# A change to a kernel

A Trainium2 kernel in Tile. Each change is traced through the code before it is run; then its result is given, and at the end why.

## The inputs

From the reference program:

~~~python
kernel_name = 'mk_decoder_preln_d1_seqx_r4_2af991'
~~~

The reference program's inputs, by name, type and shape:

~~~text
x: float32 [4, 512, 512]
ctx_2048: float32 [4, 64, 512]
L0_attn_Wq: float32 [2048, 512]
L0_attn_Wk: float32 [2048, 512]
L0_attn_Wv: float32 [2048, 512]
L0_attn_Wa: float32 [16, 512]
L0_attn_Wb: float32 [16, 512]
L0_attn_Wg: float32 [2048, 512]
L0_attn_Wo: float32 [512, 2048]
L0_attn_cw_q: float32 [2048, 4]
L0_attn_cb_q: float32 [2048]
L0_attn_cw_k: float32 [2048, 4]
L0_attn_cb_k: float32 [2048]
L0_attn_cw_v: float32 [2048, 4]
L0_attn_cb_v: float32 [2048]
L0_attn_A_log: float32 [16]
L0_attn_dt_bias: float32 [16]
L0_attn_norm_w: float32 [2048]
L0_xattn_Wq: float32 [512, 512]
L0_xattn_bq: float32 [512]
L0_xattn_Wkv: float32 [512, 1024]
L0_xattn_bkv: float32 [1024]
L0_xattn_Wp: float32 [512, 512]
L0_xattn_bp: float32 [512]
L0_ffn_ln1_w: float32 [512]
L0_ffn_ln2_w: float32 [512]
L0_ffn_wq: float32 [512, 2048]
L0_ffn_wk: float32 [512, 512]
L0_ffn_wv: float32 [512, 512]
L0_ffn_wo: float32 [2048, 512]
L0_ffn_qnorm_w: float32 [2048]
L0_ffn_knorm_w: float32 [512]
L0_ffn_router_w: float32 [512, 8]
L0_ffn_router_bias: float32 [8]
L0_ffn_wg: float32 [8, 512, 256]
L0_ffn_wu: float32 [8, 512, 256]
L0_ffn_wd: float32 [8, 256, 512]
~~~

## The kernel

This version passes the check below. Parts that the changes do not touch are left out, as marked.

~~~python
import itertools
from contextlib import ExitStack
import numpy as np
import concourse.bass as bass
import concourse.tile as tile
from concourse import mybir
from concourse._compat import with_exitstack
F32 = mybir.dt.float32
BF16 = mybir.dt.bfloat16
AF = mybir.ActivationFunctionType
ALU = mybir.AluOpType
AX = mybir.AxisListType
PSUM = bass.MemoryType.PSUM
DRAM = bass.MemoryType.DRAM
P = 128
B, S, D = 4, 512, 512
NT = B * S // P
# ... lines 18 to 21 left out
NHG = H1 // HG
# ... lines 23 to 26 left out
LN255 = float(np.log(255.0))
H3, KV3, RD = 16, 4, 64
NE, NI = 8, 256
# ... lines 30 to 32 left out
C_ID, C_CAUSAL, C_ROPE, C_RANK, C_BEFORE, C_ONES, C_LIST, N_TAB = 0, 1, 2, 6, 7, 8, 9, 12
def _tables():
# ... lines 35 to 43 left out
    t[:, C_CAUSAL] = np.where(c <= r, 0.0, MASKED)
# ... lines 45 to 49 left out
    t[:, C_RANK, :NE] = np.arange(NE, 0, -1)
    t[:, C_RANK, NE : 2 * NE] = np.arange(NE) * B * S
# ... lines 52 to 55 left out
    n = NE * (B * S + P) // P
    rows = np.zeros((P, n, 2), np.float32)
    rows[:, :, 0] = B * S + (np.arange(P * n) % P).reshape(P, n)
    t[:, C_LIST:].reshape(P, -1)[:, : 2 * n] = rows.reshape(P, 2 * n)
    return ta, t
def row(ap, shape):
    return ap.partition_broadcast(shape[0])
@with_exitstack
def decoder(ctx: ExitStack, tc: tile.TileContext, a: dict, out: bass.AP):
# ... lines 65 to 70 left out
    ident = tab[:, C_ID, :]
    ident_i = const.tile([P, P], BF16, name="ident_i")
    nc.vector.tensor_copy(ident_i, ident)
# ... lines 74 to 76 left out
    def over(ap, n):
        return ap.unsqueeze(1).to_broadcast([P, n, ap.shape[1]])
    def along(ap, n):
        return ap.unsqueeze(2).to_broadcast([P, ap.shape[1], n])
    def rsqrt(dst, src, pool, add=0.0, mul=1.0):
        n = src.shape[1]
# ... lines 83 to 85 left out
    def layernorm(dst, src, pool):
        n = src.shape[1]
# ... lines 88 to 91 left out
            nc.vector.bn_aggr(mv[:, i, :], st)
        rs = pool.tile([P, 4], F32, name="ln_rs")
        rsqrt(rs[:, :n], mv[:, :n, 1], pool, add=1e-5)
        yield
        for i in range(n):
            nc.vector.tensor_scalar(dst[:, i, :], src[:, i, :], mv[:, i, 0:1], rs[:, i : i + 1], ALU.subtract, ALU.mult)
# ... lines 98 to 104 stand in the diff
        for n, stream in enumerate(streams):
            stream = list(stream)
            todo.append([stream[0][0], n, 0, stream])
        while todo:
            t = min(todo, key=lambda t: t[:2])
            _, length, g, kind = t[3][0]
            try:
                next(g)
                t[0] += length / steps[kind]
                t[2] += 1
            except StopIteration:
                steps[kind] = max(t[2], 1)
# ... lines 117 to 129 left out
    def within(g, turn):
        while turn and next(g, g) is not g:
            yield
    def turns(*gs):
        gs = [(g, n) for g, n in gs if g is not None]
        while gs:
            left = []
            for g, n in gs:
                if all(next(g, gs) is not gs for _ in range(n)):
                    left.append((g, n))
            gs = left
            yield
    dram = ctx.enter_context(tc.tile_pool(name="dram", bufs=1, space=DRAM))
    def rows(pool, n, src, w):
        t = pool.tile([P, w], F32, name=n, bufs=1)
        nc.sync.dma_start(t, row(a[src], [P, w]))
        return t
    def transposed(src, pool, name, bufs=2):
        kind, eye = (F32, ident) if src.dtype == F32 else (BF16, ident_i)
        tp = p_b.tile([P, KD, P], kind, name="pb")
        for kd in range(KD):
            nc.tensor.transpose(tp[:, kd, :], src[:, kd * P : (kd + 1) * P], eye)
        t = pool.tile([P, KD, P], kind, name=name, bufs=bufs)
        nc.scalar.copy(t, tp)
        return t
    def levels(dst, src, s, n, width, pool, by=1.0):
        r = pool.tile([P, H2], F32, name="fq_r", bufs=1)
        v = src.rearrange("p (n w) -> p n w", n=n)
        nc.vector.tensor_reduce(s, v, AX.X, ALU.max, apply_absolute_value=True)
# ... lines 159 to 162 left out
        nc.vector.tensor_tensor(v, v, along(r[:, :n], width), ALU.mult)
        nc.vector.tensor_scalar(src, src, MAGIC, MAGIC, ALU.add, ALU.subtract)
        nc.vector.tensor_scalar(dst, src, 127.0, -127.0, ALU.min, ALU.max)
    x1d, x2d, x3d = (dram.tile([NT, P, D], F32, name=n) for n in ("x1d", "x2d", "x3d"))
    x_kT_d, x_val_d = dram.tile([P, 3, KD, M], BF16, name="x_kT_d"), dram.tile([P, 2, D], BF16, name="x_val_d")
    x_q_d = dram.tile([NT, P, KD, P], BF16, name="x_q_d")
    ao = ctx.enter_context(tc.tile_pool(name="a_o", bufs=2))
    top = ctx.enter_context(ExitStack())
    hTs, x2s, xis, fronts = {}, {}, {}, {}
    def front(i):
        xi = xis.pop(i, None)
        if xi is None:
# ... lines 175 to 179 left out
        yield from layernorm(xn.unsqueeze(1), xi.unsqueeze(1), wx)
# ... lines 181 to 183 left out
        pq = p_b.tile([P, D], F32, name="pb")
# ... lines 185 to 191 left out
        levels(qi, q, step, H2, HD2, wx, float(1.0 / np.sqrt(np.float32(HD2))))
# ... lines 193 to 202 left out
        for r in range(4):
            q = x_q_d[i, r * HD2 : (r + 1) * HD2].unsqueeze(0).to_broadcast([3, HD2, KD, P])
# ... lines 205 to 207 left out
    def back(i):
        qT, step = fronts.pop(i)
        aT = wx.tile([P, KD, P], F32, name="xT")
        ssum = wz.tile([P, KD, 4], F32, name="ssum")
        def scores(g0, r0, out):
            ps = [p_b.tile([P, 2, M], F32, name="pb") for _ in range(2)]
# ... lines 214 to 218 left out
            for r in range(2):
                nc.vector.tensor_reduce(nm[:, r, :], ps[r], AX.X, ALU.max, negate=True)
# ... lines 221 to 230 left out
            nc.vector.tensor_scalar(ei.rearrange("p r g m -> p (r g m)"), e.rearrange("p n m -> p (n m)"), MAGIC, MAGIC, ALU.add, ALU.subtract)
            out.append(ei)
            yield
        def turned(e, out):
            tp = p_b.tile([P, 2, 2, 2, P], BF16, name="pb")
# ... lines 236 to 241 left out
            out.append(eT)
            yield
        def weighted(g0, eTs):
            both_ = wz.tile([P, 2, 2, P], F32, name="x_by", bufs=1)
            wide, by = both_[:, 0], both_[:, 1]
            part = ssum[:, g0 : g0 + 2, :].rearrange("p g r -> p (g r)")
            nc.vector.reciprocal(part, part)
            nc.vector.tensor_copy(wide.rearrange("p g (r d) -> p (g r) d", r=4), along(part, HD2))
            ts = p_b.tile([P, 2, P], F32, name="pb")
            for g in range(2):
                nc.tensor.transpose(ts[:, g, :], wide[:, g, :], ident)
            nc.scalar.copy(by, ts)
            pa = p_b.tile([P, 2, P], F32, name="pb")
# ... lines 255 to 262 left out
        for u in range(5):
            if i == 0 and u < KD:
                nc.gpsimd.tensor_scalar(wpj[:, u, :], wpj[:, u, :], x_sv[:, u : u + 1], None, ALU.mult)
            if u == 3:
                x2 = wz.tile([P, D], F32, name="x2", bufs=2)
                nc.sync.dma_start(x2, x1d[i])
            if u < 4:
                yield from scores(u // 2 * 2, u % 2 * 2, es)
            if u > 0:
                yield from turned(es.pop(0), eTs)
# ... lines 273 to 275 left out
        pw = p_b.tile([P, D], F32, name="pb")
        for kd in range(KD):
            nc.tensor.matmul(pw, aT[:, kd, :], wpj[:, kd, :], start=kd == 0, stop=kd == KD - 1)
        nc.vector.tensor_tensor(x2, pw, x2, ALU.add)
        nc.gpsimd.tensor_tensor(x2, x2, bp, ALU.add)
        nc.gpsimd.dma_start(x2d[i], x2)
        x2s[i] = x2
    def cross(i):
        return chain(front(i + 1), back(i)) if i + 1 < NT else back(i)
    with ExitStack() as st:
        keep = st.enter_context(tc.tile_pool(name="a_keep", bufs=1))
        seq = st.enter_context(tc.tile_pool(name="a_seq", bufs=2))
        live = [None, st.enter_context(tc.tile_pool(name="a_live1", bufs=2))]
        w2 = st.enter_context(tc.tile_pool(name="a_2", bufs=2))
        small = st.enter_context(tc.tile_pool(name="a_small", bufs=4))
        second = st.enter_context(ExitStack())
        live[0] = second.enter_context(tc.tile_pool(name="a_live0", bufs=4))
        def lasting(m, name, of, shape):
            own = m % of == (B * NHG - 1) % of
            return live[own].tile(shape, F32, name=name, bufs=HG * (1 if own else of - 1))
# ... lines 296 to 298 left out
        p_b = st.enter_context(tc.tile_pool(name="a_pb", bufs=4, space=PSUM))
# ... lines 300 to 316 left out
        CH = 129 * P
# ... lines 318 to 323 left out
        def clear():
            zero = ao.tile([P, S], F32, name="og", bufs=2)[:, 0 : CH // P]
# ... lines 326 to 344 left out
        def behind(engine):
# ... lines 346 to 349 left out
        def prologue(b):
            x = []
            def load(c):
# ... lines 353 to 375 left out
                tp = p_b.tile([P, KD, P], F32, name="pb")
# ... lines 377 to 383 left out
            parts = p_b.tile([P, S], F32, name="pb")
# ... lines 385 to 389 left out
            pab = p_b.tile([P, TB, 32], F32, name="pb")
# ... lines 391 to 415 left out
            pg = p_b.tile([P, 3, H1 * TB], F32, name="pb")
# ... lines 417 to 438 left out
            tp = p_b.tile([H1 * TB, 2, P], F32, name="pb")
# ... lines 440 to 459 left out
            pj = p_b.tile([P, S], F32, name="pb")
# ... lines 461 to 477 left out
        keys, pairs = {}, {}
        def stage1(m):
# ... lines 480 to 482 left out
            def rows(n):
# ... lines 484 to 497 left out
                tp = p_b.tile([P, TB, P], F32, name="pb")
# ... lines 499 to 522 left out
            for p in range(HG):
                scale(em[p], em[p], ee, p)
                pk = p_b.tile([P, TB, P], F32, name="pb")
# ... lines 526 to 528 left out
                at = lasting(m, "at", 2, [P, TB, P])
# ... lines 530 to 537 left out
                pq = p_b.tile([P, TB, P], F32, name="pb")
# ... lines 539 to 566 left out
            pss = p_b.tile([P, HG, P], F32, name="pb")
# ... lines 568 to 582 left out
        def load_blocks(m, ats):
            nb = GRP * NB
            A, T, W = (t[m % 2 * nb : (m % 2 + 1) * nb] for t in elim)
# ... lines 586 to 608 left out
            x = w2.tile([P, HG * TB, P], F32, name="X", bufs=2)
# ... lines 610 to 634 left out
                tp = p_b.tile([P, TB, P], F32, name="pb")
# ... lines 636 to 661 left out
        def stage3(m):
# ... lines 663 to 670 left out
            py = p_b.tile([P, TB, 32], F32, name="pb")
# ... lines 672 to 679 left out
            px = p_b.tile([P, TB, 96], F32, name="pb")
# ... lines 681 to 691 left out
            py = p_b.tile([P, TB, 64], F32, name="pb")
# ... lines 693 to 700 left out
            px = p_b.tile([P, TB, 64], F32, name="pb")
# ... lines 702 to 712 left out
            for c in range(TB):
# ... lines 714 to 736 left out
                for p in range(HG):
                    h = hg * HG + p
                    if c < TB - 1:
                        pn = p_s.tile([P, P], F32, name="ps")
                        nc.tensor.matmul(pn, kd_[p][:, c, :], us[p], start=True, stop=True)
                        s_ = small.tile([P, P], F32, name="state", bufs=4)
# ... lines 743 to 757 left out
                sums[b] = ao.tile([P, S], F32, name="acc", bufs=1)
# ... lines 759 to 772 left out
        def output(m):
            b, hg = divmod(m, NHG)
            og = outs.pop(m)
            wot = ao.tile([P, HG, D], F32, name="wot", bufs=2)
            nc.sync.dma_start(wot, a["a_wo"][hg])
            xs = []
            def load(c):
                xs.append(ao.tile([P, D], F32, name="x_in", bufs=2))
                (nc.gpsimd if m == NP - 1 else nc.sync).dma_start(xs[c], x_t[:, b * TB + c, :])
            if hg == NHG - 1:
                load(0)
                load(1)
            for c in range(TB):
                pw = p_b.tile([P, D], F32, name="pb")
# ... lines 787 to 794 left out
            if hg == NHG - 1:
                yield from idle(2)
                pq = p_b.tile([P, TB], F32, name="pb")
# ... lines 798 to 803 left out
                for c in range(TB):
# ... lines 805 to 807 left out
                    nc.vector.scalar_tensor_tensor(xr, xr, rs[:, c : c + 1], xs[c], ALU.mult, ALU.add)
                    if c + 2 < TB:
                        load(c + 2)
                    (nc.gpsimd if m == NP - 1 else nc.sync).dma_start(x1d[b * TB + c], xr)
                    yield
        def prepare():
# ... lines 814 to 825 left out
            nc.sync.dma_start(bk, row(a["b_bk"], [P, D]))
# ... lines 827 to 830 left out
            for kt in range(2):
                tp = p_b.tile([P, KD, P], F32, name="pb")
                for kd in range(KD):
                    nc.tensor.transpose(tp[:, kd, :], ctx_[kt][:, kd * P : (kd + 1) * P], ident)
                nc.scalar.copy(ctxT[kt], tp)
                yield
            for kt in range(2):
                pk = p_b.tile([P, D], F32, name="pb")
# ... lines 839 to 846 left out
                nc.gpsimd.tensor_tensor(kv_, kv_, along(step, HD2), ALU.mult)
                yield
                tp = p_b.tile([P, KD, P], F32, name="pb")
                for kd in range(KD):
                    nc.tensor.transpose(tp[:, kd, :], k[:, kd * P : (kd + 1) * P], ident)
# ... lines 852 to 854 left out
                nc.vector.tensor_tensor(t, chunks(tp), pieces[:, 0, :], ALU.subtract)
                yield
                nc.vector.tensor_copy(pieces[:, 1, :], t)
                nc.vector.tensor_tensor(low, t, pieces[:, 1, :], ALU.subtract)
# ... lines 859 to 861 left out
            for c in range(KD):
                pv = p_b.tile([P, 2, P], F32, name="pb")
# ... lines 864 to 866 left out
                both_ = temp()
                v, vi = both_[:, 0:M], both_[:, M:].bitcast(BF16)[:, 0:M]
# ... lines 869 to 872 left out
                tp = p_b.tile([P, 2, P], BF16, name="pb")
# ... lines 874 to 891 left out
        run(turns((stage2_inverse(0), 2), (chain(pair0, turns((stage1(1), 2), (stage2_values(0), 1))), 1), (prepare(), 1)))
        begun[1] = stage2_inverse(1)
        for m in range(NP):
            rest, turn = [], [0]
            if m == NP - 2:
# ... lines 897 to 900 left out
                bq = rows(x_keep, "bq", "b_bq", D)
                wx = top.enter_context(tc.tile_pool(name="b_x", bufs=2, side="right", reuse_waits="tile"))
                fronts_of = chain(idle(2), front(0), front(1))
                rest.append((within(fronts_of, turn), 1))
            if m == NP - 1:
# ... lines 906 to 913 left out
                bp = rows(v_keep, "bp", "b_bp", D)
                x_val = v_keep.tile([P, 2, D], BF16, name="x_val")
                nc.sync.dma_start(x_val, x_val_d)
                wz = top.enter_context(tc.tile_pool(name="b_v", bufs=2, side="right", reuse_waits="tile"))
                seam = chain(turns((fronts_of, 1), (chain(idle(3), back(0)), 1)), cross(1))
                rest.append((within(seam, turn), 2))
            if m + 2 < NP:
                if (m + 2) % NHG == 0:
                    assert (m + 2) // NHG in seqs
                rest.append((stage1(m + 2), 2))
            if m + 1 < NP:
                rest.append((stage2_values(m + 1), 1))
                rest.append((inversions(m, turn), 2))
            if (m + 4) % NHG == 0 and (m + 4) // NHG < B:
                coming = prologue((m + 4) // NHG)
                rest.append((within(coming, turn), 1))
            elif (m + 3) % NHG == 0 and (m + 3) // NHG < B:
                rest.append((coming, 1))
            if m:
                rest.append((chain(idle(1), output(m - 1)), 1))
            rest = turns(*rest)
            for _ in stage3(m):
                next(rest, None)
            turn.clear()
            run(rest)
    CAP = B * S
    LISTS = NE * CAP + NE * P
# ... lines 941 to 947 stand in the diff
        p_b = st.enter_context(tc.tile_pool(name="b_pb", bufs=6, space=PSUM, reuse_waits="tile"))
        p_1 = st.enter_context(tc.tile_pool(name="b_p1", bufs=1, space=PSUM, reuse_waits="tile"))
        wa = st.enter_context(tc.tile_pool(name="b_a", bufs=2, reuse_waits="tile"))
        mid = st.enter_context(ExitStack())
        wq_ = mid.enter_context(tc.tile_pool(name="b_q", bufs=2, reuse_waits="tile"))
        ln1 = wq_.tile([P, KD], F32, name="ln1", bufs=1)
        nc.sync.dma_start(ln1, a["c_ln1"].rearrange("(k p) -> p k", p=P))
        qw, kw = rows(wq_, "qw", "c_qn", H3 * P), rows(wq_, "kw", "c_kn", KV3 * P)
        ln2, rb = rows(keep, "ln2", "d_ln2", D), rows(keep, "rb", "d_rb", NE)
        rw = keep.tile([P, KD, NE], F32, name="rw")
# ... lines 958 to 965 left out
        def rope(t, n, c):
# ... lines 967 to 969 left out
            t2 = wq_.tile([P, 4, RD], F32, name="rope_s")
            hd = RD // 2
            nc.gpsimd.tensor_tensor(t2[:, :n, 0:hd], u[:, :, hd:RD], over(ang[:, RD : RD + hd], n), ALU.mult)
            nc.gpsimd.tensor_tensor(t2[:, :n, hd:RD], u[:, :, 0:hd], over(ang[:, RD + hd : 2 * RD], n), ALU.mult)
            nc.vector.tensor_tensor(t1[:, :n, :], u[:, :, 0:RD], over(ang[:, 0:RD], n), ALU.mult)
            nc.vector.tensor_tensor(u[:, :, 0:RD], t1[:, :n, :], t2[:, :n, :], ALU.add)
        def norms(i):
            x2 = x2s.pop(i)
            x3 = wq_.tile([P, D], F32, name="x3", bufs=1)
            yield from layernorm(x3.unsqueeze(1), x2.unsqueeze(1), small)
# ... lines 980 to 989 left out
            tp = p_b.tile([P, KD, P], F32, name="pb")
            hTs[i] = wq_.tile([P, KD, P], F32, name="hT", bufs=2)
            for kd in range(KD):
                nc.tensor.transpose(tp[:, kd, :], h[:, kd * P : (kd + 1) * P], ident)
# ... lines 994 to 997 left out
        RING = TB + 2
        kT = wa.tile([P, KV3, RING, P], F32, name="kT", bufs=1)
# ... lines 1000 to 1002 left out
        def load_q():
            n = pieces[0] % NQ
            w, c0 = chunk_q[n // 2]
            if pieces[0] < NQ * NT:
                t = wq_.tile([P, KD // 2, D], F32, name="c_q", bufs=4)
                nc.sync.dma_start(t, w[n % 2 * (D // 2) : (n % 2 + 1) * (D // 2), c0 : c0 + D].rearrange("(k p) c -> p k c", p=P))
                ahead_q.append(t)
            pieces[0] += 1
        def load_o():
            n = pieces[1] % NO
            if pieces[1] < NO * NT:
                t = wa.tile([P, 2, D], F32, name="c_o", bufs=1) if pieces[1] % 3 == 2 else ao.tile([P, 2, D], F32, name="wot", bufs=2)
                nc.sync.dma_start(t, a["c_wo"][n * 2 * P : (n + 1) * 2 * P].rearrange("(k p) c -> p k c", p=P))
                ahead_o.append(t)
            pieces[1] += 1
        pieces = [0, 0]
        for _ in range(4):
            load_q()
        def first_o():
            for _ in range(3):
                load_o()
# ... lines 1024 to 1031 stand in the diff
            def project():
                pj = p_b.tile([P, D], F32, name="pb")
                for kd in range(KD):
                    if kd % 2 == 0:
                        w = ahead_q.pop(0)
                    nc.tensor.matmul(pj, hT[:, kd, :], w[:, kd % 2, :], start=kd == 0, stop=kd == KD - 1)
                    if kd % 2:
                        load_q()
                return pj
            def channels(t, dst):
                tp = p_b.tile([P, 4, P], F32, name="pb")
                for n in range(4):
                    nc.tensor.transpose(tp[:, n, :], t[:, n * P : (n + 1) * P], ident)
                nc.scalar.copy(dst, tp)
            val = wa.tile([P, KV3, P], F32, name="val", bufs=RING)
# ... lines 1047 to 1060 left out
            for g in range(4):
# ... lines 1062 to 1067 left out
                if before is not None:
                    qT.append(wa.tile([P, 4, P], F32, name="qT", bufs=6))
# ... lines 1070 to 1073 left out
            nc.vector.tensor_reduce(rq, sq, AX.X, ALU.add)
            rsqrt(rq, rq, small, add=1e-6 / SC2, mul=1.0 / (H3 * P) / SC2)
            yield
            qT.append(wa.tile([P, 4, P], F32, name="qT", bufs=6))
# ... lines 1078 to 1080 left out
        def scores(i, g, out):
            c = i % TB
            at = (i - c) % RING
            runs = [(0, at, min(c + 1, RING - at))]
            if at + c + 1 > RING:
                runs.append((RING - at, 0, at + c + 1 - RING))
            nk = (c + 1) * P
            qT, rq = qs[i]
            both = 2 if c < 2 else 1
# ... lines 1090 to 1092 left out
            for n in range(0, 4, both):
                ps = p_b.tile([P, both, S // both], F32, name="pb")
                for m in range(both):
# ... lines 1096 to 1098 left out
                nc.vector.tensor_tensor(diag, diag, over(tab[:, C_CAUSAL, :], both), ALU.add)
                nc.vector.tensor_reduce(nm[:, n : n + both], ps[:, :, :nk], AX.X, ALU.max, negate=True)
                nc.vector.tensor_scalar(nm[:, n : n + both], nm[:, n : n + both], rq, None, ALU.mult)
                for m in range(both):
# ... lines 1103 to 1107 left out
            out.append(e)
            yield
        def attention(i):
# ... lines 1111 to 1113 left out
            def values(g, e):
                po = p_1.tile([P, 4, P], F32, name="po")
                for k, val in enumerate(vals):
                    tp = p_b.tile([P, 4, P], F32, name="pb")
                    for n in range(4):
                        nc.tensor.transpose(tp[:, n, :], e[n][:, k * P : (k + 1) * P], ident)
                    eT = wa.tile([P, 4, P], F32, name="eT", bufs=3)
# ... lines 1121 to 1123 left out
                oTs.append(wa.tile([P, 4, P], F32, name="oT"))
                nc.vector.tensor_copy(oTs[-1], po)
                yield
            def project(g):
                oT = oTs.pop(0)
                for h in range(0, 4, 2):
                    w = ahead_o.pop(0)
# ... lines 1131 to 1134 left out
            es = early.pop(i, [])
            if not es:
                yield from scores(i, 0, es)
            for g in range(4):
                if g < 3:
                    yield from scores(i, g + 1, es)
                elif i + 1 < NT:
# ... lines 1142 to 1149 left out
                if g == 3:
                    x3 = wa.tile([P, D], F32, name="x3_in")
                    nc.sync.dma_start(x3, x3d[i])
                yield from values(g, es.pop(0))
            del qs[i]
            yield
# ... lines 1156 to 1162 stand in the diff
        lgt = keep.tile([P, NT, NE], F32, name="lgt")
        count = keep.tile([P, NE], F32, name="count")
        nc.vector.memset(count, 0.0)
        token = tab[:, C_RANK, 16 : 16 + NT]
        rank_row, first_row = tab[:, C_RANK, 0:NE], tab[:, C_RANK, NE : 2 * NE]
        def rest_of(i):
            x1 = xs.pop(i)
            x2 = ao.tile([P, D], F32, name="acc", bufs=1)
            nc.sync.dma_start(x2, x2d[i])
            ss = small.tile([P, 1], F32, name="rms_s")
            h = wa.tile([P, D], F32, name="h2", bufs=1)
            nc.scalar.activation(h, x1, AF.Square, accum_out=ss)
            yield
            r = small.tile([P, 1], F32, name="rms_r")
            rsqrt(r, ss, small, add=1e-6, mul=1.0 / D)
            yield
# ... lines 1179 to 1185 stand in the diff
            pl = p_b.tile([P, NE], F32, name="pb")
            for kd in range(KD):
                nc.tensor.matmul(pl, hT[:, kd, :], rw[:, kd, :], start=kd == 0, stop=kd == KD - 1)
            nc.vector.tensor_copy(lgt[:, i, :], pl)
            yield
        def route(i0, n):
            shape = [P, n, NE]
            flat = lambda t: t.rearrange("p n e -> p (n e)")
            sig, key, w = (small.tile(shape, F32, name=k, bufs=1) for k in ("r_sig", "r_key", "r_w"))
            hot = [small.tile(shape, F32, name=f"r_hot{k}", bufs=1) for k in range(2)]
            m = small.tile([P, n], F32, name="r_m", bufs=1)
            nc.scalar.activation(sig, lgt[:, i0 : i0 + n, :], AF.Sigmoid)
            nc.vector.tensor_tensor(key, sig, over(rb, n), ALU.add)
            for k in range(2):
                nc.vector.tensor_reduce(m, key, AX.X, ALU.max)
                nc.vector.tensor_tensor(hot[k], key, along(m, NE), ALU.is_equal)
                nc.vector.tensor_tensor(hot[k], hot[k], over(rank_row, n), ALU.mult)
                nc.vector.tensor_reduce(m, hot[k], AX.X, ALU.max)
                nc.vector.tensor_tensor(hot[k], hot[k], along(m, NE), ALU.is_equal)
                if k == 0:
                    nc.vector.scalar_tensor_tensor(key, hot[0], MASKED, key, ALU.mult, ALU.add)
# ... lines 1207 to 1212 stand in the diff
                nc.tensor.matmul(pl[:, t, :], before_i, key_i[:, t, :], start=True, stop=t == 0)
                for u in range(t):
                    nc.tensor.matmul(pl[:, t, :], ones_i, key_i[:, u, :], start=False, stop=u == t - 1)
            for t in range(n):
                nc.tensor.matmul(pl[:, n, :], ones_i, key_i[:, t, :], start=t == 0, stop=t == n - 1)
            nc.vector.tensor_tensor(w, key, sig, ALU.mult)
            nc.vector.tensor_reduce(m, w, AX.X, ALU.add)
            nc.vector.reciprocal(m, m)
            nc.vector.tensor_tensor(w, w, along(m, NE), ALU.mult)
            base = small.tile([P, NE], F32, name="r_base", bufs=1)
            nc.vector.tensor_tensor(base, count, first_row, ALU.add)
            yield
            nc.vector.tensor_tensor(sig, pl[:, 0:n, :], over(base, n), ALU.add)
            nc.vector.tensor_tensor(count, count, pl[:, n, :], ALU.add)
            place = small.tile([P, n, 2], mybir.dt.int32, name="r_place", bufs=5)
            entry = small.tile([P, n, 2, 2], F32, name="r_entry", bufs=5)
            for k in range(2):
                nc.vector.tensor_tensor(key, hot[k], sig, ALU.mult)
                nc.vector.tensor_reduce(m, key, AX.X, ALU.add)
                nc.vector.tensor_copy(place[:, :, k], m)
                nc.vector.tensor_copy(entry[:, :, k, 0], token[:, i0 : i0 + n])
                nc.vector.tensor_tensor(key, hot[k], w, ALU.mult)
                nc.vector.tensor_reduce(entry[:, :, k, 1], key, AX.X, ALU.add)
            for t in range(n):
                for k in range(2):
                    ins = nc.gpsimd.indirect_dma_start(
                        lists[:, :],
                        bass.IndirectOffsetOnAxis(place[:, t, k : k + 1].bitcast(mybir.dt.uint32), 0),
                        entry[:, t, k, :],
                        None,
                        bounds_check=LISTS - 1,
                    ).ins
                    tc.declare_no_dep(ins, group="entries", reason="a row is written once")
# ... lines 1246 to 1251 stand in the diff
        def table(n, tag, sizes, skipped, full, res):
            nb, end = small.tile([P, NE], F32, name="nb"), small.tile([P, NE], F32, name="end")
            nc.vector.tensor_scalar(nb, sizes, 1.0 / P, 0.0, ALU.mult, ALU.add)
            nc.vector.tensor_scalar(nb, nb, (0.5 / P - 0.5) if full else (0.5 - 0.5 / P), None, ALU.add)
            nc.vector.tensor_scalar(nb, nb, MAGIC, MAGIC, ALU.add, ALU.subtract)
            if skipped is not None:
                nc.vector.tensor_tensor(nb, nb, skipped, ALU.subtract)
            nc.vector.tensor_tensor_scan(end, tab[:, C_ONES, 0:NE], nb, 0.0, ALU.mult, ALU.add)
            past = small.tile([P, n, NE], F32, name=f"past{tag}", bufs=1)
            blk = tab[:, C_RANK, 32 : 32 + n]
            nc.vector.tensor_tensor(past, along(blk, NE), over(end, n), ALU.is_ge)
            be, bs = small.tile([P, n], F32, name=f"be{tag}", bufs=1), small.tile([P, n], F32, name=f"bs{tag}", bufs=1)
            nc.vector.tensor_reduce(be, past, AX.X, ALU.add)
            if skipped is not None:
                nc.vector.tensor_tensor(nb[:, 0 : NE - 1], nb[:, 0 : NE - 1], skipped[:, 1:NE], ALU.subtract)
                nc.vector.tensor_tensor(nb, nb, skipped, ALU.add)
            nc.vector.tensor_tensor(past, past, over(nb, n), ALU.mult)
            nc.vector.tensor_reduce(bs, past, AX.X, ALU.add)
            nc.vector.tensor_tensor(bs, blk, bs, ALU.subtract)
            if skipped is not None:
                nc.vector.tensor_scalar(bs, bs, skipped[:, 0:1], None, ALU.add)
            nc.vector.scalar_tensor_tensor(bs, be, float(CAP // P), bs, ALU.mult, ALU.add)
            nc.vector.tensor_tensor(bs, bs, ident[:, 0:n], ALU.mult)
            mine = small.tile([P, 1], F32, name="mine", bufs=1)
# ... lines 1276 to 1282 stand in the diff
                lists.rearrange("(n s) c -> n (s c)", s=P),
                bass.IndirectOffsetOnAxis(at[0:n, 0:1].bitcast(mybir.dt.uint32), 0),
                bounds_check=LISTS // P - 1,
            ).ins
            for name in entered:
                tc.add_manual_dep(ins, name, mybir.DependencyInfo(mybir.DependencyClass.Sync, mybir.DependencyReason.DATA), reason="entries")
            if full:
                nc.vector.tensor_tensor(done_early, nb, end, ALU.subtract)
                nc.vector.tensor_scalar(done_early, done_early, float(EARLY), 0.0, ALU.add, ALU.max)
                nc.vector.tensor_tensor(done_early, done_early, nb, ALU.min)
# ... lines 1293 to 1307 stand in the diff
            return chain(turns((norms(i - 1), 1), (itertools.islice(g, 6), 1)), g)
        def load_experts():
            while done[0] < 2:
                yield
            top.close()
            mid.close()
            we = st.enter_context(tc.tile_pool(name="d_w", bufs=1, reuse_waits="tile"))
            gu, d = we.tile([P, NE, KD, 2, NI], F32, name="w_gu"), we.tile([P, NE, NI // P, D], F32, name="w_d")
            experts_w.extend((gu, d))
            for e in range(NE):
# ... lines 1318 to 1327 left out
        Q, X, W = 1.36, 3.1, 1.03
        at_x = [(2 - X + (i - 2) * W, W, crossing(i), "cross") for i in range(2, NT)]
        for n, t in enumerate((-0.6, 0.2, 1.0)):
            at_x[n] = (t, 0.8, *at_x[n][2:])
        at_x[-1] = (*at_x[-1][:2], last(chain(at_x[-1][2], norms(NT - 1))), "cross")
        at_q = [(i - Q, 1.0, qkv(i), "qkv") for i in range(NT)]
        for n, (t, d) in enumerate(((-0.6, 0.6), (0.0, 0.6), (0.6, 0.95))):
            at_q[n] = (t, d, *at_q[n][2:])
        at_q[-1] = (*at_q[-1][:2], last(at_q[-1][2]), "qkv")
        at_a = [(i, 1.0, attention(i), f"attention{i % TB}") for i in range(NT)]
        at_r, ahead, later = [], [], []
        for i in range(NT - 1):
# ... lines 1340 to 1345 stand in the diff
                g, kind = chain(g, route(12, 3)), "route"
            at_r.append((i + 1.06, 0.5, g, kind))
        run(turns((output(NP - 1), 1), (norms(0), 1), (seam, 1)))
        weave(at_a, at_q, at_x, at_r, [(-0.6, 0.1, first_o(), "first_o")], [(NT - Q, 0.9, load_experts(), "load")])
        w_gu, w_d = experts_w
        end_of = chain(rest_of(NT - 1), route(NT - 1, 1), table(NBLK - EARLY, "", count, done_early, False, later))
        rows_of, experts = {}, {}
# ... lines 1353 to 1360 stand in the diff
            t = wa.tile([P, 4, P], F32, name="qT", bufs=6)
            n = reach(b)
            nc.gpsimd.indirect_dma_start(t.rearrange("p a b -> p (a b)"), None, hd[0:n, :], where(b), bounds_check=n - 1)
            rows_of[b] = t
        def expert_of(b):
            if b == -EARLY or b >= 0 and b % 11 == 0:
                who, n, m = (ahead[2], 0, EARLY) if b < 0 else (later[2], b, 11)
                _, vs = nc.values_load_multi_w_load_instructions(
                    who[0:1, n : n + m],
                    engines=[mybir.EngineType.PE],
                    min_val=0,
                    max_val=NE - 1,
                    skip_runtime_bounds_check_because="a count of at most 8, clamped to 7 above",
# ... lines 1374 to 1378 left out
        def turned(b):
            t = rows_of.pop(b)
            tp = p_b.tile([P, KD, P], F32, name="pb")
            for kd in range(KD):
                nc.tensor.transpose(tp[:, kd, :], t[:, kd, :], ident)
            hTs[b] = wa.tile([P, KD, P], F32, name="eT", bufs=3)
            nc.vector.tensor_copy(hTs[b], tp)
        def gate_up(b):
            hT = hTs.pop(b)
            e = expert_of(b)
            pg = p_b.tile([P, 2, NI], F32, name="pb")
            for kd in range(KD):
                nc.tensor.matmul(pg, hT[:, kd, :], w_gu[:, bass.ds(e, 1), kd, :, :], start=kd == 0, stop=kd == KD - 1)
# ... lines 1392 to 1395 left out
        def down(b):
            sg = acts.pop(b)
            tp = p_b.tile([P, NI // P, P], F32, name="pb")
            for k in range(NI // P):
                nc.tensor.transpose(tp[:, k, :], sg[:, k * P : (k + 1) * P], ident)
            aT = ao.tile([P, S], F32, name=("og", "x_in")[b % 2], bufs=2)
            nc.scalar.copy(aT[:, 0:NI], tp.rearrange("p a b -> p (a b)"))
            yield
            py = p_1.tile([P, D], F32, name=("po", "pw")[b % 2])
            for k in range(NI // P):
# ... lines 1406 to 1413 stand in the diff
                fetch_rows(b)
            turned(b0)
            yield
            turned(b0 + 1)
            yield
            gate_up(b0)
# ... lines 1420 to 1429 left out
                run(d)
                if b + 4 < b1:
                    fetch_rows(b + 4)
                yield
        first = blocks_of(-EARLY, 0, 0)
        run(turns((end_of, 1), (itertools.islice(first, EARLY * 3 - 3), 1)))
# ... lines 1436 to 1442 stand in the diff
        return np.ascontiguousarray(np.asarray(v))
    ta, t = _tables()
    d = {"tables": t, "a_tables": ta, "x": A(i["x"]).reshape(B * S, D)}
    w = np.stack([A(i[f"L0_attn_W{c}"]) for c in "qkvg"])
    d["a_w"] = A(w.reshape(4, NHG, HG * P, KD, P).transpose(1, 4, 0, 3, 2))
    d["a_wo"] = A(A(i["L0_attn_Wo"]).T.reshape(NHG, HG, P, D).transpose(0, 2, 1, 3))
    ab = np.concatenate([A(i["L0_attn_Wa"]), A(i["L0_attn_Wb"])])
    d["a_wab"] = A(ab.reshape(32, KD, P).transpose(2, 1, 0))
    cw = np.stack([A(i[f"L0_attn_cw_{c}"]) for c in "qkv"]).reshape(3, H1, P, 4)
    cb = np.stack([A(i[f"L0_attn_cb_{c}"]) for c in "qkv"]).reshape(3, H1, P)
# ... lines 1453 to 1460 left out
    d.update(b_wq=i["L0_xattn_Wq"], b_wkv=i["L0_xattn_Wkv"], b_wp=i["L0_xattn_Wp"], b_bq=i["L0_xattn_bq"], b_bp=i["L0_xattn_bp"])
    d.update(b_bk=bkv[:D], b_bv=bkv[D:].reshape(KD, P).T)
    f = {n: i[f"L0_ffn_{n}"] for n in ("wq", "wk", "wv", "wo", "qnorm_w", "knorm_w", "ln1_w", "ln2_w", "router_w", "router_bias", "wg", "wu", "wd")}
    d.update(c_wq=f["wq"], c_wk=f["wk"], c_wv=f["wv"], c_wo=f["wo"], c_qn=f["qnorm_w"], c_kn=f["knorm_w"], c_ln1=f["ln1_w"])
    d.update(d_ln2=f["ln2_w"], d_rw=f["router_w"], d_rb=f["router_bias"], d_wg=f["wg"], d_wu=f["wu"], d_wd=f["wd"])
    return {k: A(v) for k, v in d.items()}
def _program(arrays):
    import concourse.bacc as bacc
    nc = bacc.Bacc("TRN2", target_bir_lowering=False, num_devices=1)
    aps = {
        n: nc.dram_tensor(f"in_{n}_dram", v.shape, mybir.dt.from_np(v.dtype), kind="ExternalInput").ap()
        for n, v in arrays.items()
    }
    o = nc.dram_tensor("out_0_dram", (B * S, D), F32, kind="ExternalOutput").ap()
# ... lines 1475 to 1483 left out
~~~

## The check

Each version is built for the chip and then run in the instruction-level simulator with its race detector on. The run must end, and the outputs must be finite and agree with the reference within bounds. A version can fail by a data race, a semaphore race, a deadlock, NaN or inf, wrong values, a read of memory that it has not written, or a refusal by the build. The simulator fills memory that was never written with NaN and refuses most reads of bytes that still belong to an earlier tile. Tile gives a tile its slot at its first write; tiles of one tag take their slots in the order in which the code first writes them, while other ready work may be reordered; a deadlock over slots is found when the kernel is built.

## Change 1, to the kernel above

~~~diff
--- before.py
+++ after.py
@@ -98,7 +98,7 @@
     def chain(*gs):
         for g in gs:
             yield from g
-    steps = {"first_o": 3, "cross": 30, "qkv": 12, "rest_of": 4, "route": 10, "load": 26}
+    steps = {"first_o": 3, "cross": 30, "qkv": 12, "rest_of": 4, "route": 10, "spares": 24, "load": 26}
     steps.update((f"attention{c}", n) for c, n in enumerate((37, 41, 53, 57)))
     def weave(*streams):
         todo = []
@@ -941,7 +941,7 @@
     lists = dram.tile([LISTS, 2], F32, name="lists")
     nc.sync.dma_start(lists.rearrange("(p n) c -> p (n c)", p=P), a["tables"][:, C_LIST:N_TAB, :].rearrange("p a b -> p (a b)")[:, 0 : LISTS // P * 2])
     hd = dram.tile([CAP + P, D], F32, name="hd")
-    acc = dram.tile([CAP + P, D], F32, name="acc")
+    spares = dram.tile([2 * NE * P + P, 2], F32, name="spares")
     with ExitStack() as st:
         keep = st.enter_context(tc.tile_pool(name="b_keep", bufs=1, reuse_waits="tile"))
         small = st.enter_context(tc.tile_pool(name="b_small", bufs=4, reuse_waits="tile"))
@@ -1024,8 +1024,7 @@
                 yield
         zero = wa.tile([P, 4, P], F32, name="eT", bufs=3).rearrange("p a b -> p (a b)")
         nc.gpsimd.memset(zero, 0.0)
-        for t in (hd, acc):
-            nc.gpsimd.dma_start(t[CAP : CAP + P], zero)
+        nc.gpsimd.dma_start(hd[CAP : CAP + P], zero)
         def qkv(i):
             c = i % TB
             hT = hTs.pop(i)
@@ -1156,7 +1155,7 @@
             yield from project(3)
             nc.vector.tensor_tensor(x3, pw, x3, ALU.add)
             xs[i] = x3
-        xs, entered = {}, []
+        xs, entered, stored, spared, keys = {}, [], [], [], {}
         before_i, ones_i = (keep.tile([P, P], BF16, name=n) for n in ("before_i", "ones_i"))
         nc.gpsimd.tensor_copy(before_i, tab[:, C_BEFORE, :])
         nc.gpsimd.tensor_copy(ones_i, tab[:, C_ONES, :])
@@ -1179,7 +1178,7 @@
             nc.vector.scalar_tensor_tensor(h, x1, r, ln2, ALU.mult, ALU.mult)
             nc.sync.dma_start(hd[i * P : (i + 1) * P], h)
             nc.gpsimd.tensor_tensor(x2, x2, x1, ALU.add)
-            nc.sync.dma_start(acc[i * P : (i + 1) * P], x2)
+            stored.append(nc.sync.dma_start(out[i * P : (i + 1) * P], x2).ins.name)
             yield
             hT = transposed(h, wa, "eT", bufs=3)
             yield
@@ -1207,6 +1206,7 @@
             nc.vector.tensor_tensor(key, hot[0], hot[1], ALU.add)
             key_i = small.tile(shape, BF16, name="r_key_i", bufs=1)
             nc.vector.tensor_copy(key_i, key)
+            keys[i0] = key_i
             yield
             pl = p_b.tile([P, n + 1, NE], F32, name="pb")
             for t in range(n):
@@ -1246,6 +1246,55 @@
                     tc.add_to_no_dep_group("entries", ins)
                     entered.append(ins.name)
                 yield
+        def spare_tokens():
+            key_i = keys.pop(0)
+            shape = [P, 2, NE]
+            pl = p_b.tile([P, 3, NE], F32, name="pb")
+            nc.tensor.matmul(pl[:, 0, :], before_i, key_i[:, 0, :], start=True, stop=True)
+            nc.tensor.matmul(pl[:, 1, :], before_i, key_i[:, 1, :], start=True, stop=False)
+            nc.tensor.matmul(pl[:, 1, :], ones_i, key_i[:, 0, :], start=False, stop=True)
+            for t in range(2):
+                nc.tensor.matmul(pl[:, 2, :], ones_i, key_i[:, t, :], start=t == 0, stop=t == 1)
+            own, rank, mine = (small.tile(shape, F32, name=f"s_{k}", bufs=1) for k in ("own", "rank", "mine"))
+            sel = small.tile([P, NE], F32, name="s_sel", bufs=1)
+            nc.vector.tensor_scalar(sel, pl[:, 2, :], P + 0.5, None, ALU.is_ge)
+            nc.vector.tensor_copy(own, key_i[:, 0:2, :])
+            nc.vector.tensor_copy(rank, pl[:, 0:2, :])
+            yield
+            t2 = along(token[:, 0:2], NE)
+            nc.vector.tensor_scalar(mine, own, 2.0, -1.0, ALU.mult, ALU.add)
+            nc.vector.tensor_tensor(mine, mine, over(sel, 2), ALU.mult)
+            nc.vector.tensor_tensor(own, mine, own, ALU.subtract)
+            nc.vector.tensor_scalar(own, own, 1.0, None, ALU.add)
+            nc.vector.tensor_scalar(mine, rank, 2.0, None, ALU.mult)
+            nc.vector.tensor_tensor(mine, mine, t2, ALU.subtract)
+            nc.vector.tensor_tensor(mine, mine, over(sel, 2), ALU.mult)
+            nc.vector.tensor_tensor(rank, mine, rank, ALU.subtract)
+            nc.vector.tensor_tensor(rank, rank, t2, ALU.add)
+            yield
+            nc.vector.scalar_tensor_tensor(rank, over(first_row, 2), 2.0 * P / CAP, rank, ALU.mult, ALU.add)
+            nc.vector.tensor_scalar(rank, rank, 2.0 * NE * P, None, ALU.subtract)
+            nc.vector.tensor_tensor(rank, rank, token[:, 0:1].unsqueeze(2).to_broadcast(shape), ALU.subtract)
+            nc.vector.tensor_tensor(rank, rank, own, ALU.mult)
+            nc.vector.tensor_tensor(rank, rank, token[:, 0:1].unsqueeze(2).to_broadcast(shape), ALU.add)
+            place = small.tile(shape, mybir.dt.int32, name="s_place", bufs=1)
+            nc.vector.tensor_scalar(place, rank, 2.0 * NE * P, None, ALU.add)
+            entry = small.tile([P, 2, 2], F32, name="s_entry", bufs=1)
+            nc.vector.tensor_copy(entry, along(token[:, 0:2], 2))
+            yield
+            for t in range(2):
+                for e in range(NE):
+                    ins = nc.gpsimd.indirect_dma_start(
+                        spares[:, :],
+                        bass.IndirectOffsetOnAxis(place[:, t, e : e + 1].bitcast(mybir.dt.uint32), 0),
+                        entry[:, t, :],
+                        None,
+                        bounds_check=2 * NE * P + P - 1,
+                    ).ins
+                    tc.declare_no_dep(ins, group="spares", reason="a row of a list is written once, the rows behind are not read")
+                    tc.add_to_no_dep_group("spares", ins)
+                    spared.append(ins.name)
+                    yield
         EARLY, NBLK = 6, 2 * CAP // P + NE - 1
         assert 3 * S * 2 - NE * (P - 1) > (EARLY - 1) * P
         done_early = keep.tile([P, NE], F32, name="early")
@@ -1276,7 +1325,8 @@
             nc.vector.tensor_reduce(mine, bs, AX.X, ALU.add)
             at = small.tile([P, 1], mybir.dt.int32, name="at", bufs=1)
             nc.vector.tensor_copy(at, mine)
-            both_ = wa.tile([P, D], F32, name="h2", bufs=1)[:, 0 : 2 * P]
+            both = wa.tile([P, D], F32, name="h2", bufs=1)
+            both_ = both[:, 0 : 2 * P]
             ins = nc.gpsimd.indirect_dma_start(
                 both_[0:n],
                 None,
@@ -1293,15 +1343,37 @@
             nc.vector.tensor_scalar(be, be, float(NE - 1), None, ALU.min)
             who = small.tile([P, n], mybir.dt.int32, name=f"who{tag}", bufs=1)
             nc.vector.tensor_copy(who, be)
-            yield
-            pe = p_b.tile([P, 2, n], F32, name="pb")
+            if not full:
+                nc.vector.scalar_tensor_tensor(be, be, 2.0, ident[:, 0:n], ALU.mult, ALU.mult)
+                nc.vector.tensor_reduce(mine, be, AX.X, ALU.add)
+                at = small.tile([P, 1], mybir.dt.int32, name="at2", bufs=1)
+                nc.vector.tensor_copy(at, mine)
+                ins = nc.gpsimd.indirect_dma_start(
+                    both[0:n, 2 * P : 4 * P],
+                    None,
+                    spares.rearrange("(n s) c -> n (s c)", s=P),
+                    bass.IndirectOffsetOnAxis(at[0:n, 0:1].bitcast(mybir.dt.uint32), 0),
+                    bounds_check=2 * NE,
+                ).ins
+                for name in spared:
+                    tc.add_manual_dep(ins, name, mybir.DependencyInfo(mybir.DependencyClass.Sync, mybir.DependencyReason.DATA), reason="spares")
+            yield
+            pe = p_b.tile([P, 3, n], F32, name="pb")
             for k in range(2):
                 nc.tensor.transpose(pe[:, k, :], both_[0:n].rearrange("p (s c) -> p c s", c=2)[:, k, :], ident[0:n, 0:n])
             tok = small.tile([P, n], mybir.dt.int32, name=f"tok{tag}", bufs=1)
             nc.vector.tensor_copy(tok, pe[:, 0, :])
             weight = small.tile([P, n], F32, name=f"weight{tag}", bufs=1)
             nc.vector.tensor_copy(weight, pe[:, 1, :])
-            res.extend((tok, weight, who))
+            to = tok
+            if not full:
+                nc.tensor.transpose(pe[:, 2, :], both[0:n, 2 * P : 4 * P].rearrange("p (s c) -> p c s", c=2)[:, 0, :], ident[0:n, 0:n])
+                nc.vector.tensor_copy(bs, pe[:, 0, :])
+                nc.vector.scalar_tensor_tensor(be, bs, float(CAP), pe[:, 2, :], ALU.is_ge, ALU.mult)
+                nc.vector.scalar_tensor_tensor(bs, bs, float(CAP), bs, ALU.is_lt, ALU.mult)
+                to = small.tile([P, n], mybir.dt.int32, name="to", bufs=1)
+                nc.vector.tensor_tensor(to, bs, be, ALU.add)
+            res.extend((tok, weight, who, to))
             yield
         def crossing(i):
             g = cross(i)
@@ -1340,6 +1412,8 @@
             g, kind = rest_of(i), "rest_of"
             if i in (3, 7, 11):
                 g, kind = chain(g, route(i - 3, 4)), "route"
+            elif i == 4:
+                g, kind = chain(g, spare_tokens()), "spares"
             elif i == NT - 4:
                 g, kind = chain(g, table(EARLY, "e", count, None, True, ahead)), "route"
             elif i == NT - 2:
@@ -1353,8 +1427,8 @@
         def col(k, b):
             t, n = (ahead, b + EARLY) if b < 0 else (later, b)
             return t[k][:, n : n + 1]
-        def where(b):
-            return bass.IndirectOffsetOnAxis(col(0, b).bitcast(mybir.dt.uint32), 0)
+        def where(b, k=0):
+            return bass.IndirectOffsetOnAxis(col(k, b).bitcast(mybir.dt.uint32), 0)
         def reach(b):
             return 3 * S if b < 0 else CAP + P
         def fetch_rows(b):
@@ -1406,8 +1480,12 @@
                 nc.tensor.matmul(py, aT[:, k * P : (k + 1) * P], w_d[:, bass.ds(experts[b], 1), k, :], start=k == 0, stop=k == NI // P - 1)
             y = wa.tile([P, 4, P], F32, name="val", bufs=RING).rearrange("p a b -> p (a b)")
             nc.scalar.activation(y, py, AF.Identity, scale=col(1, b))
-            n = reach(b)
-            nc.gpsimd.indirect_dma_start(acc[0:n, :], where(b), y, None, bounds_check=n - 1, compute_op=ALU.add)
+            n = min(reach(b), CAP)
+            ins = nc.gpsimd.indirect_dma_start(out[0:n, :], where(b, 3), y, None, bounds_check=n - 1, compute_op=ALU.add).ins
+            first_ = b in (-EARLY, 0)
+            for name in stored[: n // P] if first_ else stored[:1]:
+                tc.add_manual_dep(ins, name, mybir.DependencyInfo(mybir.DependencyClass.Sync, mybir.DependencyReason.DATA), reason="rows")
+            stored[:] = [ins.name] + (stored[n // P :] if first_ else stored[1:])
             yield
         def blocks_of(b0, b1, fetched):
             for b in range(b0 + fetched, min(b0 + 4, b1)):
@@ -1436,7 +1514,6 @@
         for b in range(4):
             fetch_rows(b)
         run(first, blocks_of(0, NBLK - EARLY, 4))
-        nc.sync.dma_start(out, acc[0:CAP])
 _OUT = (B, S, D)
 def _layouts(i):
     def A(v):
~~~

### Trace

1. Hunks in order.
- `steps` gains `"spares": 24`.
- DRAM tile `acc` goes; `spares` [2·8·128+128 = 2176, 2] comes, with no initial fill.
- `zero` now goes to `hd[CAP:CAP+P]` only.
- New `stored, spared, keys`.
- `rest_of` stores `x2` straight into `out[i*P:(i+1)*P]`.
- `route` keeps `key_i` (tag `r_key_i`, bufs=1) in `keys[i0]`.
- `spare_tokens`: PSUM `pl` [P,3,8] of tag `pb`, small tiles, 16 scatters into `spares`.
- `table`: `both` whole; for `full` false a gather from `spares`, `pe` [P,3,n], a third transpose, the index tile `to`.
- `at_r[4]` chains `spare_tokens()`.
- `where(b, k)`; `down` scatter-adds into `out` with manual edges; the final copy goes.

2. Is `keys[0]` alive when popped? `at_r[3]` is `chain(rest_of(3), route(0, 4))`. `weave` keeps one head per stream, so `route(0,4)` is traced before `at_r[4]`. The next writer of `r_key_i` is `route(4,4)` at i=7, traced after the reads at i=4. The slot frees after those reads, so no cycle forms.

3. PSUM groups in `pl`, one bank, bf16 operands on both sides.
- Slice 0: start and stop.
- Slice 1: start clears the bank's bits, then `ones_i` accumulates onto it.
- Slice 2: start at t=0, add at t=1.
No group is open when another starts. The Trainium skill, PSUM — Partial Sum Buffer, states that a start clears bits and not data, so slices 0 and 1 survive. Each reader (`sel`, `rank`) takes one PSUM input. `pl[:,0:2]` is the count of earlier members of expert e among tokens 0..255; slice 2 is the total cnt.

4. Arithmetic, with k the membership bit and r the member rank. `sel` = cnt ≥ 128.5.
- `own` = (2k−1)·sel − k + 1: sel=0 gives 1−k, sel=1 gives k.
- `rank` = (2r − tok)·sel − r + tok: sel=0 gives tok − r, the rank among non-members; sel=1 gives r.
- `first_row`·256/2048 = e·256.
- Chosen tokens go to row e·256 + rank; the rest go to 2048 + p, taking `token[:,0]` as p (its fill lies in lines left out).
The largest row is 2175, equal to `bounds_check`. Fill: sel=0 means cnt ≤ 128, so at least 128 non-members; sel=1 means at least 129 members. Rows e·256..e·256+127 are always written.

5. Scatters into `spares`. Within one DMA (fixed t, e) the chosen rows differ by rank, and dump rows differ by p. Across DMAs the dump rows 2048+p are written several times, under the `declare_no_dep` group `spares`, the form used for `entries`. Whether the race detector accepts real overlap inside such a group, the Trainium skill does not say. This stays open as a possible race.

6. The gather from `spares`. `be` is clamped to 7; `be·2·ident` reduced gives 2·expert of block p on partition p. The view has 2176/128 = 17 rows, bound 16; indices are 0, 2, …, 14, which are the written blocks of step 4. n = NBLK − EARLY = 2·2048/128 + 7 − 6 = 33. The destination `both[0:33, 256:512]` fits D = 512 and is disjoint from `both_`. The edges on `spared` order it behind all 16 scatters. The source pattern spans rows 128..255 of each list, which may be unwritten, but no index selects them.

7. `pe` is 3·33·4 = 396 bytes, one bank. Slice 2 is written only when `full` is false and read only there. The third transpose follows two Vector reads of the bank, which Tile serializes. `be` = (tok ≥ CAP)·spare, `bs` = (tok < CAP)·tok, so `to` is the token or the spare. `who` and `at2` read `be` before it is overwritten, and Tile tracks those. Each `scalar_tensor_tensor` has at most one PSUM input.

8. Are indices unique within one scatter-add? The Trainium skill, DMA: Bandwidth & Descriptors, warns that a repeated index loses additions. A partial block of e holds real members and spares at the padded slots.
- sel=0: spares are non-members of e, never equal to a real token.
- sel=1: spares are the first 128 members among tokens 0..255. List positions follow the same rank, so these fill block 0 of e entirely. With cnt ≥ 129 the padded block is block 1 or later and is disjoint from them.
- Surplus blocks: `be` = 8 before the clamp, `bs`·128 points at or behind NE·CAP, into the padding region of `lists`; all slots take expert 7's 128 distinct spares. Range: 39 blocks against at least 32 used; a surplus index is 8·16 + (blk − total), which can pass `LISTS // P - 1` = 135 only if the surplus exceeds 8; with 33 later blocks and at least 26 used it is at most 6.
Padded slots add weight 0 times a product of zero `hd` rows, so the spare rows gain 0.

9. Early blocks use `to = tok`; they are full blocks, with n = 1536 and tokens below 1536 since `table(EARLY…)` runs at i=12 after `route(8,4)`. That bound is unchanged.

10. Edges in `down`. At b = −6, `stored` holds names 0..14 or 0..15. The scatter waits on `stored[:12]`, which cover rows 0..1535. Then `stored` = [ins, s12, …]. For b = −5..−1 each waits on `stored[0]`, the previous scatter, so the read-modify-writes form a chain. s15 appends at the end and writes rows 1920..2047, outside `out[0:1536]`. At b = 0, n = 2048, `stored[:16]` = [ins(−1), s12..s15], since `end_of` is traced before `blocks_of(0, …)`. Afterwards `stored` = [ins], and b = 1..32 chain. This needs `down(0)` traced after `down(−1)`: `run(first, blocks_of(0, …))` is either sequential or interleaved, and its body is left out. If interleaved, every scatter still waits on `stored[0]`, the last one traced, so the chain holds.

11. The removed final copy took only its own wait on `acc`; the last scatter-add is now the last write of `out`, and Tile drains at the kernel's tail. SBUF growth is a few hundred bytes. The `steps` entry changes only the trace order, and slot holds in `spare_tokens` end before its first `yield`.

12. No certain fault was found. Ranked possibilities: the overlapping dump-row writes of step 5 reported as a race, then a simulator complaint over unwritten parts of `spares`. The riskiest new access is the scatter-add into `out`, closed by the `add_manual_dep(… reason="rows")` loop and by the `sel` choice of spares. The forecast is a pass.

Verdict before the run: it passes the check (chance of passing: 66 in 100).

### Result

The version failed with a data race.

~~~text
RaceCondition: Single-core race (core 0)
WRITE(spares_17152) without proper synchronization with prior op WRITE(spares_17152) that updates DMASW1_49 to 64, but this WRITE only waited on DMASW1_49 >= 48. Both are SDMA packets (numbered per (queue, engine) ring, over the whole run, in the order their producers registered them): prior is packet #25 on SWDGE queue 0 (qPoolDynamic) engine 0; current is packet #27 on SWDGE queue 0 (qPoolDynamic) engine 0: same ring (engine 0), but no packet from #25 up to (not including) #27 carries DMB or WB, and a bit on the later packet itself orders nothing before it. Remedy: DMB or WB on the earlier p [cut]
Prior Instruction I-21522 :  PL DMACopy wait:S[DVE_49]>=2743 out=[dt.float32@spares_17152_set:[[2, 2176], [1, 2]]] in=[dt.float32@s_entry_21505_set:[[4, 128], [1, 2]], dt.uint32@s_place_21503_set:[[16, 128], [1, 1]], R[Pool_val_2175_21520]] queue=qPoolDynamic mode=Copy oob_is_err=True cce_op=AluOpType.bypass single_packet=False ant_dge_precooked=False  update:S[DMASW1_49]+=16
Current Instruction I-21560 :  PL DMACopy wait:S[DMASW3_49]>=48 out=[dt.float32@spares_17152_set:[[2, 2176], [1, 2]]] in=[dt.float32@s_entry_21505_set:[[4, 128], [1, 2]], dt.uint32@s_place_21503_set+2:[[16, 128], [1, 1]], R[Pool_val_2175_21558]] queue=qPoolDynamic mode=Copy oob_is_err=True cce_op=AluOpType.bypass single_packet=False ant_dge_precooked=False  update:S[DMASW3_49]+=16
~~~

## Trying a fix

Step 5 found it. I-21522 (offset 0, e=0) and I-21560 (`+2`, e=2) both write row 2048+p for a token that both lists pass over; waiting on DMASW3_49 does not cover DMASW1_49 reaching 64. The undeclared overlap needs a private dump row per entry.

~~~diff
--- before.py
+++ after.py
@@ -942,5 +942,5 @@
     nc.sync.dma_start(lists.rearrange("(p n) c -> p (n c)", p=P), a["tables"][:, C_LIST:N_TAB, :].rearrange("p a b -> p (a b)")[:, 0 : LISTS // P * 2])
     hd = dram.tile([CAP + P, D], F32, name="hd")
-    spares = dram.tile([2 * NE * P + P, 2], F32, name="spares")
+    spares = dram.tile([4 * NE * P, 2], F32, name="spares")
     with ExitStack() as st:
         keep = st.enter_context(tc.tile_pool(name="b_keep", bufs=1, reuse_waits="tile"))
@@ -1275,7 +1275,9 @@
             nc.vector.scalar_tensor_tensor(rank, over(first_row, 2), 2.0 * P / CAP, rank, ALU.mult, ALU.add)
             nc.vector.tensor_scalar(rank, rank, 2.0 * NE * P, None, ALU.subtract)
-            nc.vector.tensor_tensor(rank, rank, token[:, 0:1].unsqueeze(2).to_broadcast(shape), ALU.subtract)
+            nc.vector.tensor_scalar(mine, t2, float(NE), None, ALU.mult)
+            nc.vector.scalar_tensor_tensor(mine, over(first_row, 2), 1.0 / CAP, mine, ALU.mult, ALU.add)
+            nc.vector.tensor_tensor(rank, rank, mine, ALU.subtract)
             nc.vector.tensor_tensor(rank, rank, own, ALU.mult)
-            nc.vector.tensor_tensor(rank, rank, token[:, 0:1].unsqueeze(2).to_broadcast(shape), ALU.add)
+            nc.vector.tensor_tensor(rank, rank, mine, ALU.add)
             place = small.tile(shape, mybir.dt.int32, name="s_place", bufs=1)
             nc.vector.tensor_scalar(place, rank, 2.0 * NE * P, None, ALU.add)
@@ -1290,5 +1292,5 @@
                         entry[:, t, :],
                         None,
-                        bounds_check=2 * NE * P + P - 1,
+                        bounds_check=4 * NE * P - 1,
                     ).ins
                     tc.declare_no_dep(ins, group="spares", reason="a row of a list is written once, the rows behind are not read")
~~~

Entries passed over go to row 2048 + 8·tok + e, at most 2048 + 8·255 + 7 = 4095, and chosen ones keep e·256 + rank. All 16 scatters then write disjoint rows, as the group declares. The view grows to 32 rows while the gather still picks 0 to 14. The open risk is a fault hidden behind this one: the manual edges of the scatter-adds into `out`, or the partly unwritten `spares`. Chance of passing: 76 in 100.

The patched version passed the check.

The run confirms that one row per (t, e, p), up to row 4095, ends the race; the patched version was not run on a chip. The patch cures the fault: the group still draws no waits between the 16 scatters, and their rows no longer overlap. That the rows are distinct rests on `token[:, 0:2]` holding each of 0..255 once, and its fill lies in lines left out. A private dump row was one cure and not the only one: a wait for completion between scatters that share a row would also order the writes. It gives up 1920 more rows of `spares` and two more Vector instructions. The pass also covers the gather over partly unwritten `spares` and the edges of the scatter-adds, though neither was tested alone.

## Why change 1 failed

The deciding rule comes from the message: being on one queue and engine does not order the writes of two DMAs. The order that the kernel can ask for is a wait for the earlier DMA's completion. `declare_no_dep` drops that wait, so the rows have to differ unless another wait orders the two DMAs. In the printed code before the change the only such group was `entries`, protected by "a row is written once".

On a chip the failing writes would be unordered too, but the gather's indices 0..14 never reach block 16, so only the checker objects.

The trace in hindsight. Step 5 found the place: "Across DMAs the dump rows 2048+p are written several times". It then leaned on "the form used for `entries`" and left the matter open. Step 12 ranked it first and still forecast a pass. The assumption was that `declare_no_dep` might excuse an overlap; it only drops the waits. The printed reasons showed the difference: `entries` claims "a row is written once", while `spares` adds "the rows behind are not read", which admits repeated writes.

Step 11 says that the slot holds in `spare_tokens` end before its first `yield`. That is true of `key_i` and `pl`, but `own`, `rank` and `mine` are used after it. Their `s_` tags have no other user in the printed code, so nothing waits for their slots.

Step 8 is off by one: the number of used blocks is at least 32, so blocks 32..38 give at most 7 surplus blocks, index 134, inside 135. The second possibility of step 12, a complaint over unwritten parts of `spares`, did not come true: the patched version leaves such parts too, and it passed.

To carry over. When scatters to one tensor are put in a `declare_no_dep` group, work out the destination index of every partition in every DMA of the group, masked-out partitions included. A dump row shared by two such DMAs is an unordered double write, even if nothing reads it, unless some other wait orders the two.
